# A change to a kernel

A Trainium2 kernel in raw Bass for eight cores. Each change is traced through the code before it is run; then its result is given, and at the end why.

## The inputs

From the reference program:

~~~python
kernel_name = 'mk_prb_d1_jaxref_1024_f3efc2'
def setup_inputs(seed: int = 0):
    np.random.seed(seed)
    _w = jnp.asarray
    def _L0_attn_setup():
        import jax, jax.numpy as jnp
        import numpy as np
        NUM_HEADS = 16
        DIM = 1024
        HARMONICS = 32
        B, L = (2, 2048)
        def holo_linear(x, basis, phase, amp):
            resonance = jnp.einsum('bli,hi->blh', x, basis)
            w = amp * jnp.cos(phase)
            return jnp.einsum('blh,oh->blo', resonance, w)
        key = jax.random.key(seed)
        ks = jax.random.split(key, 13)
        two_pi = 2.0 * np.pi
        def make_proj(k0, k1):
            basis = jax.random.normal(k0, (HARMONICS, DIM), dtype=jnp.float32)
            basis = basis / jnp.linalg.norm(basis, axis=1, keepdims=True)
            phase = jax.random.normal(k1, (DIM, HARMONICS), dtype=jnp.float32) * two_pi
            amp = jnp.ones((DIM, HARMONICS), dtype=jnp.float32) / HARMONICS
            return (basis, phase, amp)
        x = jax.random.normal(ks[0], (B, L, DIM), dtype=jnp.float32)
        bq, pq, aq = make_proj(ks[1], ks[2])
        bk, pk, ak = make_proj(ks[3], ks[4])
        bv, pv, av = make_proj(ks[5], ks[6])
        bo, po, ao = make_proj(ks[7], ks[8])
        return {'x': x, 'basis_q': bq, 'phase_q': pq, 'amp_q': aq, 'basis_k': bk, 'phase_k': pk, 'amp_k': ak, 'basis_v': bv, 'phase_v': pv, 'amp_v': av, 'basis_o': bo, 'phase_o': po, 'amp_o': ao}
    _L0_attn_in = _L0_attn_setup()
    def _L0_ffn_setup():
        import jax, jax.numpy as jnp
        import numpy as np
        B, S, D = (1, 2048, 1024)
        E, K, F = (8, 2, 1408)
        NS = 2
        SCALE = 2.5
        def _swiglu_mlp(x, wg, wu, wd):
            return jax.nn.silu(x @ wg) * (x @ wu) @ wd
        key = jax.random.key(seed)
        ks = jax.random.split(key, 8)
        s = 0.02
        return {'hidden_states': jax.random.normal(ks[0], (B, S, D), jnp.float32), 'gate_w': jax.random.normal(ks[1], (E, D), jnp.float32) * s, 'w_gate': jax.random.normal(ks[2], (E, D, F), jnp.float32) * s, 'w_up': jax.random.normal(ks[3], (E, D, F), jnp.float32) * s, 'w_down': jax.random.normal(ks[4], (E, F, D), jnp.float32) * s, 'sw_gate': jax.random.normal(ks[5], (D, F * NS), jnp.float32) * s, 'sw_up': jax.random.normal(ks[6], (D, F * NS), jnp.float32) * s, 'sw_down': jax.random.normal(ks[7], (F * NS, D), jnp.float32) * s}
    _L0_ffn_in = _L0_ffn_setup()
    _d = {
        "L0_attn_x": _L0_attn_in["x"],
        "L0_attn_basis_q": _L0_attn_in["basis_q"],
        "L0_attn_phase_q": _L0_attn_in["phase_q"],
        "L0_attn_amp_q": _L0_attn_in["amp_q"],
        "L0_attn_basis_k": _L0_attn_in["basis_k"],
        "L0_attn_phase_k": _L0_attn_in["phase_k"],
        "L0_attn_amp_k": _L0_attn_in["amp_k"],
        "L0_attn_basis_v": _L0_attn_in["basis_v"],
        "L0_attn_phase_v": _L0_attn_in["phase_v"],
        "L0_attn_amp_v": _L0_attn_in["amp_v"],
        "L0_attn_basis_o": _L0_attn_in["basis_o"],
        "L0_attn_phase_o": _L0_attn_in["phase_o"],
        "L0_attn_amp_o": _L0_attn_in["amp_o"],
        "L0_ffn_gate_w": _L0_ffn_in["gate_w"],
        "L0_ffn_w_gate": _L0_ffn_in["w_gate"],
        "L0_ffn_w_up": _L0_ffn_in["w_up"],
        "L0_ffn_w_down": _L0_ffn_in["w_down"],
        "L0_ffn_sw_gate": _L0_ffn_in["sw_gate"],
        "L0_ffn_sw_up": _L0_ffn_in["sw_up"],
        "L0_ffn_sw_down": _L0_ffn_in["sw_down"],
    }
    _x0 = _d["L0_attn_x"]
    _d["L0_attn_x"] = jax.random.normal(jax.random.fold_in(jax.random.key(seed), 1), (8, 2048, 1024), dtype=_x0.dtype)
    del _x0
    return _d
~~~

## The kernel

This version passes the check below. Parts that the changes do not touch are left out, as marked.

~~~python
import numpy as np
from contextlib import ExitStack
import concourse.bass as bass
import concourse.mybir as mybir
from concourse.bass_utils import run_bass_kernel_spmd
F32 = mybir.dt.float32
BF16 = mybir.dt.bfloat16
I32 = mybir.dt.int32
AF = mybir.ActivationFunctionType
ALU = mybir.AluOpType
AX = mybir.AxisListType.X
T = 2048
D = 1024
NC8 = 8
NT = 16
NTG = 4
NHEAD = 16
HARM = 32
# ... lines 19 to 21 left out
NFS = 22
NHID = NMOE + NFS
GSZ = 4
BIG = 100.0
EPS_LN = 1e-5
TWO_PI = 6.283185307179586
# ... lines 28 to 34 stand in the diff
NG = NHEAD // 4
# ... lines 36 to 51 stand in the diff
def build_nc():
    nc = bass.Bass("TRN2", target_bir_lowering=False)
    x_h = nc.dram_tensor("x", [T, D], F32, kind="ExternalInput")
    par_h = nc.dram_tensor("par", [128, NPAR], F32, kind="ExternalInput")
    w_gate_h = nc.dram_tensor("w_gate", [E, D, 1408], F32, kind="ExternalInput")
    w_up_h = nc.dram_tensor("w_up", [E, D, 1408], F32, kind="ExternalInput")
    w_down_h = nc.dram_tensor("w_down", [E, 1408, D], F32, kind="ExternalInput")
    sw_gate_h = nc.dram_tensor("sw_gate", [D, 2816], F32, kind="ExternalInput")
    sw_up_h = nc.dram_tensor("sw_up", [D, 2816], F32, kind="ExternalInput")
    sw_down_h = nc.dram_tensor("sw_down", [2816, D], F32, kind="ExternalInput")
    out_h = nc.dram_tensor("out", [T, D], F32, kind="ExternalOutput")
    xn_d = nc.dram_tensor("xn_d", [T, D], BF16, kind="Internal")
    list_d = nc.dram_tensor("list_d", [128 * 128, 2], F32, kind="Internal")
    def sb(name, shape, dtype, stack, side=None):
        if side is None:
            return stack.enter_context(nc.sbuf_tensor(name, shape, dtype))
        return stack.enter_context(nc.sbuf_tensor(name, shape, dtype, side=side))
    def pt(name, shape, dtype, stack):
        return stack.enter_context(nc.psum_tensor(name, shape, dtype))
    so = ExitStack()
    ident_bf = sb("ident_bf", [128, 128], BF16, so)
    ident_f = sb("ident_f", [128, 128], F32, so)
# ... lines 74 to 76 left out
    triu = sb("triu", [128, 128], BF16, so)
    ones_sq = sb("ones_sq", [128, 128], BF16, so)
    slot_addr = sb("slot_addr", [128, 128], I32, so)
    slot_ent = sb("slot_ent", [128, 256], F32, so)
# ... lines 81 to 146 stand in the diff
    p_q = [pt(f"p_q{b}", [128, 512], F32, st1p) for b in range(2)]
# ... lines 148 to 182 stand in the diff
    xgT0 = [sb(f"xgT0_{b}", [128, D], BF16, st5) for b in range(2)]
    xgT1 = [sb(f"xgT1_{b}", [128, D], BF16, st5) for b in range(2)]
    silu = [sb(f"silu{b}", [128, 512], BF16, st5) for b in range(2)]
    g_tm = [sb(f"g_tm{b}", [128, 1408], BF16, st5) for b in range(2)]
    gT = [sb(f"gT{b}", [128, 1408], BF16, st5) for b in range(2)]
# ... lines 188 to 195 stand in the diff
    p_u = [pt(f"p_u{b}", [128, 512], F32, st5p) for b in range(2)]
    p_y = [pt(f"p_y{b}", [128, 512], F32, st5p) for b in range(2)]
    p_gt = pt("p_gt", [128, 1024], BF16, st5p)
# ... lines 199 to 202 left out
    def v3(th):
        return th.ap().rearrange("p (i e) -> p i e", e=8)
    def b3(th16):
# ... lines 206 to 212 stand in the diff
            if t + 1 < MT:
                with eng.If_cmp(count, t + 1, "IS_GT"):
                    go(t + 1)
# ... lines 216 to 225 left out
    def slot_col(th, e, t, w=1):
        return th[:, (e * MT + t) * w:(e * MT + t + 1) * w]
    def weight_piece(e, j):
        b = e % 2
        if j < 4:
            dst, src = (weg[b], w_gate_h) if j < 2 else (weu[b], w_up_h)
            c0 = (j % 2) * 4
            return (dst.ap()[:, c0 * 1408:(c0 + 4) * 1408].rearrange("p (c f) -> p c f", c=4),
                    src[e, c0 * 128:(c0 + 4) * 128, :].rearrange("(c p) f -> p c f", p=128))
# ... lines 235 to 246 stand in the diff
        for half in range(2):
            if half == 1:
                te.wait_ge(S["t_m"], 1)
            r0 = 64 * half
# ... lines 251 to 256 left out
            for h in range(half, NHEAD, 2):
                c, q = h // 2, 32 * (h % 4)
                mm = te.matmul(p_g8[1][q:q + 32, (h // 4) * 128:(h // 4 + 1) * 128],
                               w_bf[r0:r0 + 64, 512 + c * 32:512 + (c + 1) * 32],
                               baso4[r0:r0 + 64, c * 128:(c + 1) * 128], start=True, stop=True)
            mm.then_inc(S["t_m"], 1)
        def logits_and_v(i):
# ... lines 264 to 272 left out
            for c in range(NC8):
                mm = te.matmul(p_g8[i % 2][:, 0:8], xnl_t[i % 2][:, c * 128:(c + 1) * 128],
                               rhs48[:, c * 48:c * 48 + 8], start=False, stop=(c == NC8 - 1))
            mm.then_inc(S["t_g8"], 1)
        def project(tg):
            if tg >= 1:
                te.wait_ge(S["v_qp"], 2 * tg)
            for c in range(NC8):
                mm = te.matmul(p_q[0][:, :], bask4[:, c * 128:(c + 1) * 128], fm(xnh_fm, c, tg),
# ... lines 282 to 299 left out
        for i in range(NT):
# ... lines 301 to 311 left out
            for c in range(NC8):
                mm = te.transpose(p_tl[b][:, c * 128:(c + 1) * 128],
# ... lines 314 to 323 left out
        for k in range(2):
            mm = te.transpose(p_g8[0][0:1, k * 128:(k + 1) * 128], cm2[:, k:k + 1], ident_f[:])
        mm.then_inc(S["t_cm"], 1)
# ... lines 327 to 330 left out
        te.wait_ge(S["a_qp"], 2 * NTG)
        def scores(s):
            qb, g, kc, pr = STEPS[s]
            if s >= 2:
                te.wait_ge(S["a_exp"], s - 1)
            for j in range(2):
                r0 = 32 * (2 * pr + j)
                mm = te.matmul(p_s[pr][:, j * 512:(j + 1) * 512],
                               resk4[r0:r0 + 32, kc * 128:(kc + 1) * 128],
                               qp[r0:r0 + 32, g * T + qb * 512:g * T + qb * 512 + 512],
                               start=True, stop=True)
            mm.then_inc(S["t_st"], 1)
        def weighted_values(s):
# ... lines 344 to 433 stand in the diff
                                  ident_bf[:])
            mm.then_inc(done, 1)
        te.wait_ge(S["d_g0"], 16)
        x_transposes(p_gt, xg0, S["t_x0"])
        for e in range(E):
            b = e % 2
            k0 = e * MT
            def tile(t):
                k = k0 + t
                if t == 0:
                    te.wait_ge(S["dwe0"] if b == 0 else S["dwe1"], 96 * (e // 2 + 1))
# ... lines 445 to 449 left out
                def gate_up(blk):
                    n = 3 * k + blk
                    f0, fn = FBLK[blk]
                    if n >= 2:
                        te.wait_ge(S["a_si"], max(n - 1, 3 * k0))
                    for c in range(NC8):
                        mm = te.matmul(p_g[n % 2][:, 0:fn], xT[:, c * 128:(c + 1) * 128],
# ... lines 457 to 461 left out
                    for c in range(NC8):
                        mm = te.matmul(p_u[n % 2][:, 0:fn], xT[:, c * 128:(c + 1) * 128],
# ... lines 464 to 466 left out
                def g_transposes(blk, bank):
                    te.wait_ge(S["v_g"], 3 * k + blk + 1)
                    f0, fn = FBLK[blk]
# ... lines 470 to 519 left out
    def vector_program(v, S):
        own = 0
        def chain(inst):
            nonlocal own
            own += 1
            inst.then_inc(S["v_self"], 1)
# ... lines 526 to 575 left out
        for dst, c0 in ((bask4, C_BK), (baso4, C_BO)):
# ... lines 577 to 582 left out
        v.tensor_copy(rhs_v[:, :, 8:16],
                      gwd.ap().rearrange("p (c h) -> p c h", c=NC8)).then_inc(S["v_params"], 1)
        v.wait_ge(S["a_sin"], 1)
        v.tensor_tensor(w_bf[:], cw_f[:], par[:, C_AM:C_AM + 1024],
                        ALU.mult).then_inc(S["v_w"], 1)
        stats(0)
        rstd_nbias(0)
# ... lines 590 to 595 stand in the diff
                            bass.AP(p_g8[i % 2], 0, [[512, 128], [1, 8], [8, 2]]), AX, ALU.add)
            v.tensor_copy(resv[:, i * HARM:(i + 1) * HARM],
                          p_g8[i % 2][:, 16:48]).then_inc(S["v_lg"], 1)
        def project_out(tg):
            v.wait_ge(S["t_k"], tg + 1)
            v.tensor_copy(resk4[:, tg * 512:(tg + 1) * 512], p_q[0][:, :]).then_inc(S["v_k"], 1)
# ... lines 602 to 623 left out
            v.tensor_copy(xnh_tm[b][:], xn_f[b][:]).then_inc(S["v_xnh"], 1)
# ... lines 625 to 709 left out
        v.wait_ge(S["v_self"], own)
        chain(v.tensor_tensor(comb_all[:], mk1[:], mk2[:], ALU.add))
        v.wait_ge(S["v_self"], own)
# ... lines 713 to 720 stand in the diff
        chain(v.tensor_single_scalar(nrow_i[:], nrow[:], 127.0, ALU.add))
        v.wait_ge(S["v_self"], own)
        chain(v.tensor_tensor(v3(spos), v3(spos),
# ... lines 724 to 727 left out
        v.tensor_single_scalar(ntile[:], nrow_i[:], 1, ALU.max).then_inc(S["v_nt"], 1)
# ... lines 729 to 739 left out
        v.wait_ge(S["v_self"], own)
        chain(v.tensor_tensor(rank[:], rank[:], spos[:], ALU.add))
        v.wait_ge(S["v_self"], own)
# ... lines 743 to 802 stand in the diff
            def tile(t):
                k = k0 + t
                def glu(blk):
                    n = 3 * k + blk
                    f0, fn = FBLK[blk]
# ... lines 808 to 811 left out
                    v.scalar_tensor_tensor(g_tm[k % 2][:, f0:f0 + fn], silu[n % 2][:, 0:fn],
                                           list_sb[:, 2 * k + 1:2 * k + 2],
                                           p_u[n % 2][:, 0:fn],
                                           ALU.mult, ALU.mult).then_inc(S["v_g"], 1)
                def g_copy(blk, bank):
                    f0, fn = FBLK[blk]
# ... lines 818 to 840 left out
    def scalar_program(s, S):
# ... lines 842 to 872 left out
        for i in range(NT):
# ... lines 874 to 876 left out
            s.wait_ge(S["v_nb"], i + 1)
            if i >= 2:
                s.wait_ge(S["v_xnl"], i - 1)
            s.activation(xn_f[b][:], x_tm[i % 4][:], AF.Identity, scale=rstd[b][:],
                         bias=nbias[b][:]).then_inc(S["a_xn"], 1)
# ... lines 882 to 888 left out
        s.activation(s_all[:], s_all[:], AF.Exp).then_inc(S["a_exps"], 1)
        s.wait_ge(S["v_bias"], 1)
        for k in range(NSTEP):
            s.wait_ge(S["t_st"], k + 1)
            if k >= 4:
# ... lines 894 to 911 stand in the diff
            k0 = e * MT
            def tile(t):
                k = k0 + t
                for blk, (f0, fn) in enumerate(FBLK):
# ... lines 916 to 919 left out
                    s.activation(silu[n % 2][:, 0:fn], p_g[n % 2][:, 0:fn],
                                 AF.Silu).then_inc(S["a_si"], 1)
# ... lines 922 to 943 left out
    def gpsimd_program(g, S):
        g.iota(iota2d[:, :], [[1, 128]], channel_multiplier=-1,
               allow_small_or_imprecise_dtypes=True).then_inc(S["g_iota"], 1)
        g.iota(v3(idxB_all), [[0, 16], [1, 8]], base=int(BIG), channel_multiplier=0,
               allow_small_or_imprecise_dtypes=True).then_inc(S["g_iota"], 1)
        g.iota(v3(tokid), [[128, 16], [0, 8]], channel_multiplier=1,
# ... lines 950 to 989 stand in the diff
            k0 = e * MT
            landed = S["dwe1"] if e % 2 == 0 else S["dwe0"]
            def load_next(t):
                if e + 1 < E:
                    for j in WPIECES[t]:
                        dst, src = weight_piece(e + 1, j)
                        g.dma_start(dst, src).then_inc(landed, 16)
            def tile(t):
# ... lines 998 to 1019 left out
                g.indirect_dma_start(
                    out_h[:, :], bass.IndirectOffsetOnAxis(ap=slot_col(tok_idx, e, t), axis=0),
                    y_sb[k % 2][:, :], None, compute_op=ALU.add).then_inc(S[f"d_sc_{e}"], 16)
# ... lines 1023 to 1028 left out
    def sync_program(sy, S):
        for i in range(4):
            sy.dma_start(x_tm[i][:, :], x_h[i * 128:(i + 1) * 128, :]).then_inc(S[f"dx{i}"], 16)
        for i in range(NT):
            sy.wait_ge(S["v_xnh"], i + 1)
            sy.dma_start(xn_d[i * 128:(i + 1) * 128, :], xnh_tm[i % 2][:, :]
                         ).then_inc(S[f"dxn{i % 2}"], 16)
            if i + 4 < NT:
                sy.wait_ge(S["a_xn"], i + 1)
                sy.dma_start(x_tm[i % 4][:, :], x_h[(i + 4) * 128:(i + 5) * 128, :]
                             ).then_inc(S[f"dx{i % 4}"], 16)
# ... lines 1040 to 1052 stand in the diff
            sy.dma_start(out_h[i * 128:(i + 1) * 128, :], o4[b][:, :]
                         ).then_inc(S["doa"] if b == 0 else S["dob"], 16)
        sy.wait_ge(S["doa"], 16 * (NT // 2))
        sy.wait_ge(S["dob"], 16 * (NT // 2))
    with ExitStack() as st_sem:
        S = {nm: st_sem.enter_context(nc.semaphore(nm)) for nm in SEM_NAMES}
# ... lines 1059 to 1099 left out
~~~

## The check

Each version is built for the chip and then run in the instruction-level simulator with its race detector on. The run must end, and the outputs must be finite and agree with the reference within bounds. A version can fail by a data race, a semaphore race, a deadlock, NaN or inf, wrong values, a read of memory that it has not written, or a refusal by the build. The simulator fills memory that was never written with NaN and refuses most reads of bytes that still belong to an earlier tile.

## Change 1, to the kernel above

~~~diff
--- before.py
+++ after.py
@@ -28,7 +28,6 @@
 HALF_PI = 1.5707963267948966
 INV_2PI = 1.0 / TWO_PI
 PI_LO = 3.1415925
-GROUPS = [list(range(g, min(g + GSZ, NFS))) for g in range(0, NFS, GSZ)]
 FBLK = ((0, 512), (512, 512), (1024, 384))
 MT = NT
 WPIECES = ((0, 1), (2, 3), (4,), (5,))
@@ -36,16 +35,24 @@
 STEPS = [(qb, g, kc, pr) for qb in range(NTG) for g in range(NG)
          for kc in range(NT) for pr in range(2)]
 NSTEP = len(STEPS)
+NUNIT = NFS * NTG
+FILL0, FILL1 = 30, 500
+WDA = 8
+def blocks_done(s):
+    return max(0, min(4 * NUNIT, (s + 1 - FILL0) * 4 * NUNIT // (FILL1 - FILL0)))
+def units_at(s, part):
+    return [q // 4 for q in range(blocks_done(s - 1), blocks_done(s)) if q % 4 == part]
 C_BQ, C_BK, C_BV, C_BO, C_GW, C_PH, C_AM, NPAR = 0, 256, 512, 768, 1024, 1088, 2112, 3136
 SEM_NAMES = (
     "g_iota", "d_par", "v_self", "v_const", "v_cwred", "a_sin", "v_params", "v_w",
-    "t_m", "v_m", "dx0", "dx1", "dx2", "dx3", "v_bn", "a_sd", "v_nb", "a_xn", "v_xnh", "v_xnl", "dxn0", "dxn1",
+    "t_m", "v_m", "dx0", "dx1", "dx2", "dx3", "v_bn", "a_sd", "v_nb", "a_xn", "v_xnh", "v_xnl",
+    "dxn0", "dxn1",
     "t_th", "t_tl", "a_fm", "a_xl", "t_g8", "v_lg", "t_k", "v_k", "t_rq", "a_rq",
     "t_qp", "v_qp", "a_qp", "v_cm", "t_cm", "v_mval", "t_bb", "v_bias",
     "v_sub", "a_exps", "v_comb", "v_mask", "t_rk", "v_addr", "v_nt", "d_ls", "d_list", "v_idx",
-    "t_st", "a_exp", "t_pv", "v_pvs", "v_rn", "t_ro", "a_ro", "t_ao", "v_acc",
-    "dxa", "dxb", "dwa", "dwb", "t_xg", "t_xu", "a_silu", "v_gu",
-    "t_dn", "v_add", "t_o", "v_o", "doa", "dob",
+    "t_st", "a_exp", "t_pv", "v_pv", "v_rn", "t_ro", "a_ro",
+    "dws0", "dws1", "dwd", "t_xg", "a_th", "v_h", "t_xu", "v_gl",
+    "dxa", "dxb", "t_dn", "v_o", "doa", "dob",
     "t_g", "t_u", "t_gt", "t_x0", "t_x1", "t_y", "a_si", "a_x0", "a_x1", "a_y",
     "v_g", "v_gt", "v_y", "d_g0", "g_scd", "dwe0", "dwe1",
 ) + tuple(f"d_g1_{e}" for e in range(8)) + tuple(f"d_sc_{e}" for e in range(8))
@@ -81,66 +88,58 @@
     list_sb = sb("list_sb", [128, 256], F32, so)
     tok_idx = sb("tok_idx", [128, 128], I32, so)
     ntile = sb("ntile", [128, 8], I32, so)
-    st_x = ExitStack()
-    xnh_fm = sb("xnh_fm", [128, NC8 * T], BF16, st_x)
-    st_a = ExitStack()
-    qp = sb("qp", [128, NG * T], BF16, st_a)
-    resk4 = sb("resk4", [128, T], BF16, st_a)
-    resv = sb("resv", [128, NT * HARM], BF16, st_a)
-    w_bf = sb("w_bf", [128, 4 * 256], BF16, st_a)
-    w_am = sb("w_am", [32, 512], BF16, st_a)
-    gt4 = sb("gt4", [128, NG * 128], BF16, st_a)
-    basq = sb("basq", [128, NC8 * HARM], BF16, st_a)
-    bask4 = sb("bask4", [128, NC8 * 128], BF16, st_a)
-    baso4 = sb("baso4", [128, NC8 * 128], BF16, st_a)
-    rhs48 = sb("rhs48", [128, NC8 * 48], BF16, st_a)
-    p_sb = [sb(f"p_sb{b}", [128, 1024], BF16, st_a) for b in range(4)]
-    pvs = [sb(f"pvs{b}", [128, 512], F32, st_a) for b in range(2)]
-    rz = sb("rz", [128, 512], F32, st_a)
-    reso4 = sb("reso4", [128, T], BF16, st_a)
+    w_bd = sb("w_bd", [128, D], BF16, so)
+    reso4 = sb("reso4", [128, T], BF16, so)
     st1 = ExitStack()
-    par = sb("par_sb", [128, NPAR], F32, st1, side="right")
-    iota2d = sb("iota2d", [128, 128], F32, st1, side="right")
-    cw_t = sb("cw_t", [128, 1024], F32, st1, side="right")
-    cw_k = sb("cw_k", [128, 1024], I32, st1, side="right")
-    cw_f = sb("cw_f", [128, 1024], F32, st1, side="right")
-    gwd = sb("gwd", [128, 64], F32, st1, side="right")
-    x_tm = [sb(f"x_tm{b}", [128, D], F32, st1, side="right") for b in range(4)]
-    xn_f = [sb(f"xn_f{b}", [128, D], F32, st1, side="right") for b in range(2)]
-    xnh_tm = [sb(f"xnh_tm{b}", [128, D], BF16, st1, side="right") for b in range(2)]
-    xnl_tm = [sb(f"xnl_tm{b}", [128, D], BF16, st1, side="right") for b in range(2)]
-    xnl_t = [sb(f"xnl_t{b}", [128, D], BF16, st1, side="right") for b in range(2)]
-    bst = [sb(f"bst{b}", [128, 12], F32, st1, side="right") for b in range(2)]
-    mv = [sb(f"mv{b}", [128, 2], F32, st1, side="right") for b in range(2)]
-    std = [sb(f"std{b}", [128, 1], F32, st1, side="right") for b in range(2)]
-    rstd = [sb(f"rstd{b}", [128, 1], F32, st1, side="right") for b in range(2)]
-    nbias = [sb(f"nbias{b}", [128, 1], F32, st1, side="right") for b in range(2)]
-    resq = [sb(f"resq{b}", [HARM, 512], BF16, st1, side="right") for b in range(2)]
-    colmax = sb("colmax", [128, 8], F32, st1, side="right")
-    cm2 = sb("cm2", [128, 2], F32, st1, side="right")
-    mrow = sb("mrow", [1, 4], F32, st1, side="right")
-    mval = sb("mval", [1, 1], BF16, st1, side="right")
-    lg_all = sb("lg_all", [128, 128], F32, st1, side="right")
-    s_all = sb("s_all", [128, 128], F32, st1, side="right")
-    eq_all = sb("eq_all", [128, 128], F32, st1, side="right")
-    mk1 = sb("mk1", [128, 128], F32, st1, side="right")
-    mk2 = sb("mk2", [128, 128], F32, st1, side="right")
-    idxB_all = sb("idxB_all", [128, 128], F32, st1, side="right")
-    m16 = sb("m16", [128, 16], F32, st1, side="right")
-    m2_16 = sb("m2_16", [128, 16], F32, st1, side="right")
-    z16 = sb("z16", [128, 16], F32, st1, side="right")
-    rw16 = sb("rw16", [128, 16], F32, st1, side="right")
+    sb("scratch_gap", [128, 2 * T], BF16, st1)
+    w_bf = sb("w_bf", [128, 4 * 256], BF16, st1)
+    w_am = sb("w_am", [32, 512], BF16, st1)
+    basq = sb("basq", [128, NC8 * HARM], BF16, st1)
+    bask4 = sb("bask4", [128, NC8 * 128], BF16, st1)
+    baso4 = sb("baso4", [128, NC8 * 128], BF16, st1)
+    rhs48 = sb("rhs48", [128, NC8 * 48], BF16, st1)
+    par = sb("par_sb", [128, NPAR], F32, st1)
+    iota2d = sb("iota2d", [128, 128], F32, st1)
+    cw_t = sb("cw_t", [128, 1024], F32, st1)
+    cw_k = sb("cw_k", [128, 1024], I32, st1)
+    cw_f = sb("cw_f", [128, 1024], F32, st1)
+    gwd = sb("gwd", [128, 64], F32, st1)
+    x_tm = [sb(f"x_tm{b}", [128, D], F32, st1) for b in range(4)]
+    xn_f = [sb(f"xn_f{b}", [128, D], F32, st1) for b in range(2)]
+    xnh_tm = [sb(f"xnh_tm{b}", [128, D], BF16, st1) for b in range(2)]
+    xnl_tm = [sb(f"xnl_tm{b}", [128, D], BF16, st1) for b in range(2)]
+    xnl_t = [sb(f"xnl_t{b}", [128, D], BF16, st1) for b in range(2)]
+    bst = [sb(f"bst{b}", [128, 12], F32, st1) for b in range(2)]
+    mv = [sb(f"mv{b}", [128, 2], F32, st1) for b in range(2)]
+    std = [sb(f"std{b}", [128, 1], F32, st1) for b in range(2)]
+    rstd = [sb(f"rstd{b}", [128, 1], F32, st1) for b in range(2)]
+    nbias = [sb(f"nbias{b}", [128, 1], F32, st1) for b in range(2)]
+    resq = [sb(f"resq{b}", [HARM, 512], BF16, st1) for b in range(2)]
+    colmax = sb("colmax", [128, 8], F32, st1)
+    cm2 = sb("cm2", [128, 2], F32, st1)
+    mrow = sb("mrow", [1, 4], F32, st1)
+    mval = sb("mval", [1, 1], BF16, st1)
+    lg_all = sb("lg_all", [128, 128], F32, st1)
+    s_all = sb("s_all", [128, 128], F32, st1)
+    eq_all = sb("eq_all", [128, 128], F32, st1)
+    mk1 = sb("mk1", [128, 128], F32, st1)
+    mk2 = sb("mk2", [128, 128], F32, st1)
+    idxB_all = sb("idxB_all", [128, 128], F32, st1)
+    m16 = sb("m16", [128, 16], F32, st1)
+    m2_16 = sb("m2_16", [128, 16], F32, st1)
+    z16 = sb("z16", [128, 16], F32, st1)
+    rw16 = sb("rw16", [128, 16], F32, st1)
     tmp_all, comb_all, a16 = eq_all, lg_all, z16
-    msk = sb("msk", [128, 128], BF16, st1, side="right")
-    cum = sb("cum", [128, 136], BF16, st1, side="right")
-    rank = sb("rank", [128, 128], F32, st1, side="right")
-    nrow = sb("nrow", [128, 8], F32, st1, side="right")
-    nrow_i = sb("nrow_i", [128, 8], I32, st1, side="right")
-    tokid = sb("tokid", [128, 128], F32, st1, side="right")
-    spos = sb("spos", [128, 128], F32, st1, side="right")
-    spos_i = sb("spos_i", [128, 128], I32, st1, side="right")
-    stile = sb("stile", [128, 128], I32, st1, side="right")
-    eoff = sb("eoff", [128, 128], F32, st1, side="right")
+    msk = sb("msk", [128, 128], BF16, st1)
+    cum = sb("cum", [128, 136], BF16, st1)
+    rank = sb("rank", [128, 128], F32, st1)
+    nrow = sb("nrow", [128, 8], F32, st1)
+    nrow_i = sb("nrow_i", [128, 8], I32, st1)
+    tokid = sb("tokid", [128, 128], F32, st1)
+    spos = sb("spos", [128, 128], F32, st1)
+    spos_i = sb("spos_i", [128, 128], I32, st1)
+    stile = sb("stile", [128, 128], I32, st1)
+    eoff = sb("eoff", [128, 128], F32, st1)
     st1p = ExitStack()
     p_th = [pt(f"p_th{b}", [128, 1024], BF16, st1p) for b in range(2)]
     p_tl = [pt(f"p_tl{b}", [128, 1024], BF16, st1p) for b in range(2)]
@@ -148,35 +147,43 @@
     p_g8 = [pt(f"p_g8{b}", [128, 512], F32, st1p) for b in range(2)]
     st1p.close()
     st1.close()
+    st_g = ExitStack()
+    g_all = sb("g_all", [128, NFS * T], BF16, st_g)
+    wd_a = sb("wd_a", [128, WDA * D], BF16, st_g)
+    st_x = ExitStack()
+    xnh_fm = sb("xnh_fm", [128, NC8 * T], BF16, st_x)
+    st_x.close()
+    wd_b = sb("wd_b", [128, (NFS - WDA) * D], BF16, st_g)
+    sb("wd_rest", [128, NC8 * T - (NFS - WDA) * D], BF16, st_g)
+    st_w = ExitStack()
+    ws_g = [sb(f"ws_g{b}", [128, NC8 * 256], BF16, st_w) for b in range(2)]
+    ws_u = [sb(f"ws_u{b}", [128, NC8 * 256], BF16, st_w) for b in range(2)]
+    st_a = ExitStack()
+    qp = sb("qp", [128, NG * T], BF16, st_a)
+    resk4 = sb("resk4", [128, T], BF16, st_a)
+    resv = sb("resv", [128, NT * HARM], BF16, st_a)
+    gt4 = sb("gt4", [128, NG * 128], BF16, st_a)
+    p_sb = [sb(f"p_sb{b}", [128, 1024], BF16, st_a) for b in range(4)]
+    r_sb = sb("r_sb", [128, 512], F32, st_a)
+    z_sb = sb("z_sb", [128, 512], F32, st_a)
+    rz = sb("rz", [128, 512], F32, st_a)
+    th = [sb(f"th{b}", [128, 512], F32, st_a) for b in range(2)]
+    hg = [sb(f"hg{b}", [128, 512], F32, st_a) for b in range(2)]
     st2p = ExitStack()
     p_s = [pt(f"p_s{b}", [128, 1024], F32, st2p) for b in range(2)]
     p_pv = [pt(f"p_pv{b}", [128, 512], F32, st2p) for b in range(2)]
-    p_rk = [pt(f"p_rk{b}", [128, 512], F32, st2p) for b in range(2)]
+    p_f = [pt(f"p_f{b}", [128, 512], F32, st2p) for b in range(2)]
     st2p.close()
-    st_acc = ExitStack()
-    acc = sb("acc", [128, NC8 * T], F32, st_acc, side="right")
     st_a.close()
-    st3 = ExitStack()
-    wgbuf = [sb(f"wgbuf{b}", [128, GSZ * 1024], BF16, st3) for b in range(2)]
-    wubuf = [sb(f"wubuf{b}", [128, GSZ * 1024], BF16, st3) for b in range(2)]
-    wdbuf = [sb(f"wdbuf{b}", [128, GSZ * 1024], BF16, st3) for b in range(2)]
-    gbuf = [sb(f"gbuf{b}", [128, GSZ * T], BF16, st3) for b in range(2)]
-    sgt = [sb(f"sgt{b}", [128, 512], BF16, st3) for b in range(2)]
-    st3p = ExitStack()
-    p_xg = pt("p_xg", [128, 512], F32, st3p)
-    p_xu = pt("p_xu", [128, 512], F32, st3p)
-    p_d = [pt(f"p_d{b}", [128, 512], F32, st3p) for b in range(2)]
-    st3p.close()
-    st3.close()
+    st_w.close()
     st4 = ExitStack()
-    x4 = [sb(f"x4_{b}", [128, D], F32, st4, side="right") for b in range(2)]
-    o4 = [sb(f"o4_{b}", [128, D], F32, st4, side="right") for b in range(2)]
+    x4 = [sb(f"x4_{b}", [128, D], F32, st4) for b in range(2)]
+    o4 = [sb(f"o4_{b}", [128, D], F32, st4) for b in range(2)]
     st4p = ExitStack()
-    p_o = [pt(f"p_o{b}", [128, 512], F32, st4p) for b in range(2)]
+    p_o = [pt(f"p_o{b}", [128, 1024], F32, st4p) for b in range(2)]
     st4p.close()
     st4.close()
-    st_acc.close()
-    st_x.close()
+    st_g.close()
     st5 = ExitStack()
     xg0 = sb("xg0", [128, D], BF16, st5)
     xg1 = [sb(f"xg1_{b}", [128, D], BF16, st5) for b in range(2)]
@@ -188,8 +195,9 @@
     y_sb = [sb(f"y_sb{b}", [128, D], F32, st5) for b in range(2)]
     weg, weu, wed = [], [], []
     for b in range(2):
-        weg.append(sb(f"weg{b}", [128, NC8 * 1408], BF16, st5))
-        weu.append(sb(f"weu{b}", [128, NC8 * 1408], BF16, st5))
+        side = "right" if b == 0 else None
+        weg.append(sb(f"weg{b}", [128, NC8 * 1408], BF16, st5, side=side))
+        weu.append(sb(f"weu{b}", [128, NC8 * 1408], BF16, st5, side=side))
         wed.append(sb(f"wed{b}", [128, NFM * D], BF16, st5))
     st5p = ExitStack()
     p_g = [pt(f"p_g{b}", [128, 512], F32, st5p) for b in range(2)]
@@ -206,7 +214,6 @@
         return bass.AP(th16, 0, [[16, 128], [1, 16], [0, 8]])
     def fm(th, c, tg):
         return th[:, c * T + tg * 512: c * T + tg * 512 + 512]
-    N_ACC = NC8 * NTG
     def expert_tiles(eng, count, tile, rest):
         def go(t):
             tile(t)
@@ -235,12 +242,8 @@
         f0, f1 = (0, 6) if j == 4 else (6, NFM)
         return (wed[b].ap()[:, f0 * D:f1 * D].rearrange("p (c f) -> p c f", c=f1 - f0),
                 w_down_h[e, f0 * 128:f1 * 128, :].rearrange("(c p) f -> p c f", p=128))
-    def chunk_srcs(fi):
-        return (sw_gate_h[:, fi * 128:(fi + 1) * 128],
-                sw_up_h[:, fi * 128:(fi + 1) * 128],
-                sw_down_h[fi * 128:(fi + 1) * 128, :])
-    def weights_landed(gi):
-        return sum(3 * len(GROUPS[k]) * 16 for k in range(gi % 2, gi + 1, 2))
+    def wd_chunk(f):
+        return (wd_a, f * D) if f < WDA else (wd_b, (f - WDA) * D)
     def tensor_program(te, S):
         te.wait_ge(S["v_w"], 1)
         te.wait_ge(S["v_params"], 1)
@@ -344,90 +347,87 @@
             qb, g, kc, pr = STEPS[s]
             te.wait_ge(S["a_exp"], s + 1)
             if kc == 0 and s >= 32:
-                te.wait_ge(S["v_pvs"], 2 * (s // 32 - 1) + pr + 1)
+                te.wait_ge(S["v_pv"], 4 * (s // 32 - 1) + 2 * pr + 2)
             for j in range(2):
-                te.matmul(p_pv[pr][32 * j:32 * j + 32, :], resv[:, kc * HARM:(kc + 1) * HARM],
+                q = 64 * pr + 32 * j
+                te.matmul(p_pv[pr][q:q + 32, :], resv[:, kc * HARM:(kc + 1) * HARM],
                           p_sb[s % 4][:, j * 512:(j + 1) * 512],
                           start=(kc == 0), stop=(kc == NT - 1))
             for j in range(2):
-                mm = te.matmul(p_pv[pr][64 + 32 * j:96 + 32 * j, :], ones_sq[:, 0:32],
+                q = 64 - 64 * pr + 32 * j
+                mm = te.matmul(p_pv[pr][q:q + 32, :], ones_sq[:, 0:32],
                                p_sb[s % 4][:, j * 512:(j + 1) * 512],
                                start=(kc == 0), stop=(kc == NT - 1))
             mm.then_inc(S["t_pv"], 1)
+        def gate_up_block(q):
+            m, part = q // 4, q % 4
+            f, tg = m // NTG, m % NTG
+            b, f0 = (f // 2) % 2, (f % 2) * 128
+            if part == 0:
+                if m % 8 == 0:
+                    te.wait_ge(S[f"dws{b}"], 32 * (f // 4 + 1))
+                if m >= 1:
+                    te.wait_ge(S["v_h"], m)
+            elif part == 2 and m >= 1:
+                te.wait_ge(S["v_gl"], m)
+            ws = ws_g if part < 2 else ws_u
+            for c in range(4 * (part % 2), 4 * (part % 2) + 4):
+                mm = te.matmul(p_f[part // 2][:, :],
+                               ws[b][:, c * 256 + f0:c * 256 + f0 + 128], fm(xnh_fm, c, tg),
+                               start=(c == 0), stop=(c == NC8 - 1))
+            if part == 1:
+                mm.then_inc(S["t_xg"], 1)
+            elif part == 3:
+                mm.then_inc(S["t_xu"], 1)
         for s in range(NSTEP + 2):
             if s < NSTEP:
                 scores(s)
             if s >= 2:
                 weighted_values(s - 2)
-            if s == 28:
+            if s == FILL0 - 2:
                 te.wait_ge(S["v_mask"], 1)
-                te.matmul(p_rk[0][:, 0:128], triu[:], msk[:], start=True, stop=False)
-                te.matmul(p_rk[0][:, 0:128], ones_sq[:], cum[:, 0:128],
+                te.matmul(p_f[0][:, 0:128], triu[:], msk[:], start=True, stop=False)
+                te.matmul(p_f[0][:, 0:128], ones_sq[:], cum[:, 0:128],
                           start=False, stop=True).then_inc(S["t_rk"], 1)
-                te.matmul(p_rk[1][:, 0:8], ones_sq[:], cum[:, 128:136],
+                te.matmul(p_f[1][:, 0:8], ones_sq[:], cum[:, 128:136],
                           start=True, stop=True).then_inc(S["t_rk"], 1)
-        te.wait_ge(S["v_rn"], 2 * NTG * NG)
+            if s == FILL0 - 1:
+                te.wait_ge(S["v_nt"], 1)
+            for q in range(blocks_done(s - 1), blocks_done(s)):
+                gate_up_block(q)
         for tg in range(NTG):
-            if tg >= 2:
-                te.wait_ge(S["a_ro"], tg - 1)
+            if tg == 0:
+                te.wait_ge(S["v_pv"], 4 * NTG * NG)
+            else:
+                te.wait_ge(S["a_ro"], tg)
+            te.wait_ge(S["v_rn"], NG * (tg + 1))
             for g in range(NG):
-                mm = te.matmul(p_s[tg % 2][:, 0:512], gt4[:, g * 128:(g + 1) * 128],
+                mm = te.matmul(p_pv[0][:, :], gt4[:, g * 128:(g + 1) * 128],
                                qp[:, g * T + tg * 512:g * T + tg * 512 + 512],
                                start=(g == 0), stop=(g == NG - 1))
             mm.then_inc(S["t_ro"], 1)
-        te.wait_ge(S["a_ro"], NTG)
-        for n in range(N_ACC):
-            c8, tg = n // NTG, n % NTG
-            r0 = 32 * (c8 // 2)
-            if n >= 2:
-                te.wait_ge(S["v_acc"], n - 1)
-            te.matmul(p_pv[n % 2][:, :],
-                      w_bf[r0:r0 + 32, 768 + (c8 % 2) * 128:768 + (c8 % 2) * 128 + 128],
-                      reso4[r0:r0 + 32, tg * 512: tg * 512 + 512],
-                      start=True, stop=True).then_inc(S["t_ao"], 1)
-        te.wait_ge(S["v_acc"], N_ACC)
-        nd = 0
-        for gi, grp in enumerate(GROUPS):
-            buf = gi % 2
-            te.wait_ge(S["dwa"] if buf == 0 else S["dwb"], weights_landed(gi))
-            for loc, h in enumerate(grp):
-                for tg in range(NTG):
-                    m = h * NTG + tg
-                    if m >= 1:
-                        te.wait_ge(S["a_silu"], m)
-                    for c in range(NC8):
-                        lo = loc * 1024 + c * 128
-                        mm = te.matmul(p_xg[:, :], wgbuf[buf][:, lo:lo + 128], fm(xnh_fm, c, tg),
-                                       start=(c == 0), stop=(c == NC8 - 1))
-                    mm.then_inc(S["t_xg"], 1)
-                    if m >= 1:
-                        te.wait_ge(S["v_gu"], m)
-                    for c in range(NC8):
-                        lo = loc * 1024 + c * 128
-                        mm = te.matmul(p_xu[:, :], wubuf[buf][:, lo:lo + 128], fm(xnh_fm, c, tg),
-                                       start=(c == 0), stop=(c == NC8 - 1))
-                    mm.then_inc(S["t_xu"], 1)
-            for tg in range(NTG):
-                te.wait_ge(S["v_gu"], grp[-1] * NTG + tg + 1)
-                for dc in range(NC8):
-                    if nd >= 2:
-                        te.wait_ge(S["v_add"], nd - 1)
-                    for li in range(len(grp)):
-                        lo = li * 1024 + dc * 128
-                        mm = te.matmul(p_d[nd % 2][:, :], wdbuf[buf][:, lo:lo + 128],
-                                       gbuf[buf][:, li * T + tg * 512: li * T + tg * 512 + 512],
-                                       start=(li == 0), stop=(li == len(grp) - 1))
-                    mm.then_inc(S["t_dn"], 1)
-                    nd += 1
-        te.wait_ge(S["v_add"], nd)
-        for n in range(NT * NC8):
-            i, c8 = n // NC8, n % NC8
-            if n >= 2:
-                te.wait_ge(S["v_o"], n - 1)
-            te.transpose(p_o[n % 2][:, 0:128], acc[:, c8 * T + i * 128: c8 * T + i * 128 + 128],
-                         ident_f[:]).then_inc(S["t_o"], 1)
+        te.wait_ge(S["dwd"], 16)
+        for i in range(NT):
+            if i >= 2:
+                te.wait_ge(S["v_o"], i - 1)
+            for f in range(NFS):
+                if i == 0 and f == WDA:
+                    te.wait_ge(S["dwd"], 48)
+                wd, off = wd_chunk(f)
+                for half in range(2):
+                    te.matmul(p_o[i % 2][:, half * 512:half * 512 + 512],
+                              g_all[:, f * T + i * 128:f * T + i * 128 + 128],
+                              wd[:, off + half * 512:off + half * 512 + 512],
+                              start=(f == 0), stop=False)
+            if i % 4 == 0:
+                te.wait_ge(S["a_ro"], i // 4 + 1)
+            for half in range(2):
+                mm = te.matmul(p_o[i % 2][:, half * 512:half * 512 + 512],
+                               reso4[:, i * 128:(i + 1) * 128],
+                               w_bd[:, half * 512:half * 512 + 512], start=False, stop=True)
+            mm.then_inc(S["t_dn"], 1)
         counts = tile_counts(te)
-        te.wait_ge(S["v_o"], NT * NC8)
+        te.wait_ge(S["v_o"], NT)
         def x_transposes(bank, src, done):
             for c in range(NC8):
                 mm = te.transpose(bank[:, c * 128:(c + 1) * 128], src[:, c * 128:(c + 1) * 128],
@@ -590,6 +590,11 @@
         v.wait_ge(S["t_m"], 2)
         v.tensor_copy(w_am[:], p_g8[0][0:32, :]).then_inc(S["v_m"], 1)
         v.tensor_copy(gt4[:], p_g8[1][:, :]).then_inc(S["v_m"], 1)
+        chain(v.memset(w_bd[:], 0.0))
+        v.wait_ge(S["v_self"], own)
+        for a in range(4):
+            chain(v.tensor_copy(w_bd[32 * a:32 * a + 32, a * 256:(a + 1) * 256],
+                                w_bf[32 * a:32 * a + 32, 768:1024]))
         def logits_out(i):
             v.wait_ge(S["t_g8"], i + 1)
             v.tensor_reduce(lg_all[:, i * 8:(i + 1) * 8],
@@ -713,8 +718,8 @@
         v.tensor_tensor(slot_ent.ap().rearrange("p (i e w) -> p i e w", e=8, w=2)[:, :, :, 1],
                         v3(comb_all), b3(rw16), ALU.mult).then_inc(S["v_comb"], 1)
         v.wait_ge(S["t_rk"], 2)
-        chain(v.tensor_copy(rank[:], p_rk[0][:, 0:128]))
-        chain(v.tensor_copy(nrow[:], p_rk[1][:, 0:8]))
+        chain(v.tensor_copy(rank[:], p_f[0][:, 0:128]))
+        chain(v.tensor_copy(nrow[:], p_f[1][:, 0:8]))
         v.wait_ge(S["v_self"], own)
         v.wait_ge(S["g_iota"], 4)
         chain(v.tensor_tensor(spos[:], tokid[:], rank[:], ALU.subtract))
@@ -743,60 +748,66 @@
         chain(v.tensor_tensor(slot_addr[:], rank[:], eoff[:], ALU.add))
         v.tensor_copy(slot_ent.ap().rearrange("p (i w) -> p i w", w=2)[:, :, 0],
                       tokid[:]).then_inc(S["v_addr"], 1)
-        for n in range(2 * NTG * NG):
-            qg, pr = n // 2, n % 2
-            qb, g = qg // NG, qg % NG
+        def swish(m):
+            b = m % 2
+            v.wait_ge(S["a_th"], m + 1)
+            if m >= 2:
+                v.wait_ge(S["v_gl"], m - 1)
+            v.scalar_tensor_tensor(hg[b][:], th[b][:], 1.0, p_f[0][:, :], ALU.add,
+                                   ALU.mult).then_inc(S["v_h"], 1)
+        def swiglu(m):
+            b, f, tg = m % 2, m // NTG, m % NTG
+            v.wait_ge(S["t_xu"], m + 1)
+            v.wait_ge(S["v_h"], m + 1)
+            v.scalar_tensor_tensor(g_all[:, f * T + tg * 512:f * T + tg * 512 + 512], hg[b][:],
+                                   0.5, p_f[1][:, :], ALU.mult,
+                                   ALU.mult).then_inc(S["v_gl"], 1)
+        def take_pair(n, pr):
             r0 = 64 * pr
-            v.wait_ge(S["t_pv"], 32 * qg + 31 + pr)
-            if n >= 2:
-                v.wait_ge(S["v_rn"], n - 1)
-            v.tensor_copy(pvs[pr][:], p_pv[pr][:, :]).then_inc(S["v_pvs"], 1)
-            v.wait_ge(S["v_pvs"], n + 1)
+            v.wait_ge(S["t_pv"], 32 * n + 31 + pr)
             if n >= 1:
                 v.wait_ge(S["v_rn"], n)
-            chain(v.reciprocal(rz[0:64, :], pvs[pr][64:128, :]))
+            v.tensor_copy(r_sb[r0:r0 + 64, :], p_pv[pr][r0:r0 + 64, :]).then_inc(S["v_pv"], 1)
+            v.tensor_copy(z_sb[r0:r0 + 64, :],
+                          p_pv[pr][64 - r0:128 - r0, :]).then_inc(S["v_pv"], 1)
+        def invert(n, part):
+            v.wait_ge(S["v_pv"], 4 * n + 4)
+            if n >= 1:
+                v.wait_ge(S["v_rn"], n)
+            chain(v.reciprocal(rz[:, part * 128:part * 128 + 128],
+                               z_sb[:, part * 128:part * 128 + 128]))
+        def normalise(n):
+            qb, g = n // NG, n % NG
             v.wait_ge(S["v_self"], own)
-            v.wait_ge(S["t_pv"], 32 * qg + 32)
-            v.tensor_tensor(qp[r0:r0 + 64, g * T + qb * 512:g * T + qb * 512 + 512],
-                            pvs[pr][0:64, :], rz[0:64, :], ALU.mult).then_inc(S["v_rn"], 1)
+            v.wait_ge(S["t_pv"], 32 * n + 32)
+            v.tensor_tensor(qp[:, g * T + qb * 512:g * T + qb * 512 + 512], r_sb[:], rz[:],
+                            ALU.mult).then_inc(S["v_rn"], 1)
+        v.wait_ge(S["dxn0"], 128)
+        v.wait_ge(S["dxn1"], 128)
+        for s in range(NSTEP + 8):
+            n, k = (s - 32) // 32, (s - 32) % 32
+            if n >= 0:
+                if k < 2:
+                    take_pair(n, k)
+                elif k < 6:
+                    invert(n, k - 2)
+                elif k == 6:
+                    normalise(n)
+            if s < NSTEP:
+                for m in units_at(s, 1):
+                    swish(m)
+                for m in units_at(s, 3):
+                    swiglu(m)
         v.wait_ge(S["d_list"], 16)
         v.tensor_copy(tok_idx[:], list_sb.ap().rearrange("p (i w) -> p i w", w=2)[:, :, 0]
                       ).then_inc(S["v_idx"], 1)
-        for n in range(N_ACC):
-            c8, tg = n // NTG, n % NTG
-            v.wait_ge(S["t_ao"], n + 1)
-            v.tensor_copy(fm(acc, c8, tg), p_pv[n % 2][:, :]).then_inc(S["v_acc"], 1)
-        nd = 0
-        for gi, grp in enumerate(GROUPS):
-            buf = gi % 2
-            for loc, h in enumerate(grp):
-                for tg in range(NTG):
-                    m = h * NTG + tg
-                    gs = gbuf[buf][:, loc * T + tg * 512: loc * T + tg * 512 + 512]
-                    v.wait_ge(S["t_xu"], m + 1)
-                    v.wait_ge(S["a_silu"], m + 1)
-                    v.tensor_tensor(gs, sgt[m % 2][:], p_xu[:, :],
-                                    ALU.mult).then_inc(S["v_gu"], 1)
-            for tg in range(NTG):
-                for dc in range(NC8):
-                    v.wait_ge(S["t_dn"], nd + 1)
-                    if nd >= N_ACC:
-                        v.wait_ge(S["v_add"], nd - N_ACC + 1)
-                    else:
-                        v.wait_ge(S["v_acc"], N_ACC)
-                    v.tensor_tensor(fm(acc, dc, tg), fm(acc, dc, tg), p_d[nd % 2][:, :],
-                                    ALU.add).then_inc(S["v_add"], 1)
-                    nd += 1
-        for n in range(NT * NC8):
-            i, c8 = n // NC8, n % NC8
+        for i in range(NT):
             b = i % 2
-            v.wait_ge(S["t_o"], n + 1)
-            if c8 == 0:
-                v.wait_ge(S["dxa"] if b == 0 else S["dxb"], 16 * (i // 2 + 1))
-                if i >= 2:
-                    v.wait_ge(S["doa"] if b == 0 else S["dob"], 16 * (i // 2))
-            v.tensor_tensor(o4[b][:, c8 * 128:(c8 + 1) * 128], x4[b][:, c8 * 128:(c8 + 1) * 128],
-                            p_o[n % 2][:, 0:128], ALU.add).then_inc(S["v_o"], 1)
+            v.wait_ge(S["dxa"] if b == 0 else S["dxb"], 16 * (i // 2 + 1))
+            if i >= 2:
+                v.wait_ge(S["doa"] if b == 0 else S["dob"], 16 * (i // 2))
+            v.wait_ge(S["t_dn"], i + 1)
+            v.tensor_tensor(o4[b][:], x4[b][:], p_o[b][:, :], ALU.add).then_inc(S["v_o"], 1)
         counts = tile_counts(v)
         for e in range(E):
             k0 = e * MT
@@ -894,18 +905,19 @@
                 s.wait_ge(S["t_pv"], k - 3)
             s.activation(p_sb[k % 4][:], p_s[k % 2][:, :], AF.Exp,
                          scale=0.125, bias=bias128[:]).then_inc(S["a_exp"], 1)
+            for m in units_at(k, 1):
+                s.wait_ge(S["t_xg"], m + 1)
+                if m >= 2:
+                    s.wait_ge(S["v_h"], m - 1)
+                s.activation(th[m % 2][:], p_f[0][:, :], AF.Tanh,
+                             scale=0.5).then_inc(S["a_th"], 1)
         for tg in range(NTG):
             s.wait_ge(S["t_ro"], tg + 1)
-            s.activation(reso4[:, tg * 512: tg * 512 + 512], p_s[tg % 2][:, 0:512],
+            s.activation(reso4[:, tg * 512: tg * 512 + 512], p_pv[0][:, :],
                          AF.Copy).then_inc(S["a_ro"], 1)
-        for m in range(NFS * NTG):
-            s.wait_ge(S["t_xg"], m + 1)
-            if m >= 2:
-                s.wait_ge(S["v_gu"], m - 1)
-            s.activation(sgt[m % 2][:], p_xg[:, :], AF.Silu).then_inc(S["a_silu"], 1)
         s.wait_ge(S["v_nt"], 1)
         counts = tile_counts(s)
-        s.wait_ge(S["v_o"], NT * NC8)
+        s.wait_ge(S["v_o"], NT)
         s.wait_ge(S["t_x0"], 1)
         s.activation(xgT0[0][:], p_gt[:, :], AF.Copy).then_inc(S["a_x0"], 1)
         for e in range(E):
@@ -950,40 +962,52 @@
                allow_small_or_imprecise_dtypes=True).then_inc(S["g_iota"], 1)
         g.iota(v3(eoff), [[0, 16], [16, 8]], channel_multiplier=0,
                allow_small_or_imprecise_dtypes=True).then_inc(S["g_iota"], 1)
+        def load_pair(p):
+            b = p % 2
+            for ws, src in ((ws_g[b], sw_gate_h), (ws_u[b], sw_up_h)):
+                g.dma_start(ws.ap().rearrange("p (c f) -> p c f", c=NC8),
+                            src[:, p * 256:(p + 1) * 256].rearrange("(c p) f -> p c f", p=128)
+                            ).then_inc(S[f"dws{b}"], 16)
+        def load_down(dst, f0, f1):
+            g.dma_start(dst.rearrange("p (c f) -> p c f", c=f1 - f0),
+                        sw_down_h[f0 * 128:f1 * 128, :].rearrange("(c p) f -> p c f", p=128)
+                        ).then_inc(S["dwd"], 16)
+        def scatter_slots(j0, j1):
+            for j in range(j0, j1):
+                g.indirect_dma_start(list_d[:, :],
+                                     bass.IndirectOffsetOnAxis(ap=slot_addr[:, j:j + 1], axis=0),
+                                     slot_ent[:, 2 * j:2 * j + 2], None).then_inc(S["d_ls"], 16)
+        load_pair(0)
+        load_pair(1)
+        load_down(wd_a[:, :], 0, WDA)
         g.wait_ge(S["v_addr"], 1)
         g.wait_ge(S["v_comb"], 1)
-        for j in range(128):
-            g.indirect_dma_start(list_d[:, :],
-                                 bass.IndirectOffsetOnAxis(ap=slot_addr[:, j:j + 1], axis=0),
-                                 slot_ent[:, 2 * j:2 * j + 2], None).then_inc(S["d_ls"], 16)
-        for gi, grp in enumerate(GROUPS):
-            buf = gi % 2
-            landed = S["dwa"] if buf == 0 else S["dwb"]
-            if gi < 2:
-                g.wait_ge(S["v_acc"], N_ACC)
-            else:
-                g.wait_ge(S["t_dn"], NTG * NC8 * (gi - 1))
-            for loc, h in enumerate(grp):
-                sg, su, sd = chunk_srcs(h)
-                lo = loc * 1024
-                g.dma_start(wgbuf[buf].ap()[:, lo:lo + 1024].rearrange("p (c f) -> p c f", c=NC8),
-                            sg.rearrange("(c p) f -> p c f", p=128)).then_inc(landed, 16)
-                g.dma_start(wubuf[buf].ap()[:, lo:lo + 1024].rearrange("p (c f) -> p c f", c=NC8),
-                            su.rearrange("(c p) f -> p c f", p=128)).then_inc(landed, 16)
-                g.dma_start(wdbuf[buf][:, lo:lo + 1024], sd).then_inc(landed, 16)
-        g.wait_ge(S["t_dn"], NTG * NC8 * len(GROUPS))
-        g.wait_ge(S["v_add"], NTG * NC8 * len(GROUPS))
+        scatter_slots(0, 32)
+        for p in range(2, NFS // 2):
+            g.wait_ge(S["t_xu"], 8 * (p - 1))
+            load_pair(p)
+            if p < 5:
+                scatter_slots(32 * (p - 1), 32 * p)
+        g.wait_ge(S["t_xu"], NUNIT)
+        load_down(wd_b[:, 0:7 * D], WDA, WDA + 7)
+        load_down(wd_b[:, 7 * D:14 * D], WDA + 7, NFS)
+        g.wait_ge(S["v_rn"], NTG * NG)
+        g.wait_ge(S["t_ro"], NTG)
+        for j in range(4):
+            dst, src = weight_piece(0, j)
+            g.dma_start(dst, src).then_inc(S["dwe0"], 16)
+        g.wait_ge(S["t_dn"], NT)
         g.wait_ge(S["v_idx"], 1)
         g.wait_ge(S["dxn0"], 128)
         g.wait_ge(S["dxn1"], 128)
         g.indirect_dma_start(xg0[:, :], None, xn_d[:, :],
                              bass.IndirectOffsetOnAxis(ap=slot_col(tok_idx, 0, 0), axis=0)
                              ).then_inc(S["d_g0"], 16)
-        for j in range(6):
+        for j in (4, 5):
             dst, src = weight_piece(0, j)
             g.dma_start(dst, src).then_inc(S["dwe0"], 16)
         counts = tile_counts(g)
-        g.wait_ge(S["t_o"], NT * NC8)
+        g.wait_ge(S["v_o"], NT)
         g.wait_ge(S["doa"], 128)
         g.wait_ge(S["dob"], 128)
         for e in range(E):
@@ -1040,13 +1064,13 @@
         sy.wait_ge(S["d_ls"], 128 * 16)
         sy.dma_start(list_sb[:, :], list_d.ap().rearrange("(p r) w -> p (r w)", p=128)
                      ).then_inc(S["d_list"], 16)
-        sy.wait_ge(S["v_acc"], N_ACC)
+        sy.wait_ge(S["t_xu"], NUNIT)
         for i in range(2):
             sy.dma_start(x4[i][:, :], x_h[i * 128:(i + 1) * 128, :]
                          ).then_inc(S["dxa"] if i == 0 else S["dxb"], 16)
         for i in range(NT):
             b = i % 2
-            sy.wait_ge(S["v_o"], NC8 * (i + 1))
+            sy.wait_ge(S["v_o"], i + 1)
             if i + 2 < NT:
                 sy.dma_start(x4[b][:, :], x_h[(i + 2) * 128:(i + 3) * 128, :]
                              ).then_inc(S["dxa"] if b == 0 else S["dxb"], 16)
~~~

### Trace

1. The hunks in order.
- Constants: `GROUPS` goes; `NUNIT` = 88, `FILL0, FILL1`, `WDA`, `blocks_done` and `units_at` come. The semaphore names change, with `dws0`, `dws1` and `dwd` new.
- SBUF: `w_bd` is new in `so` and `reso4` moves there; `st1` moves left behind `scratch_gap`; `g_all`, `wd_a`, `xnh_fm`, `wd_b`, `ws_*` and `st_a` are laid out anew; `p_f` replaces `p_rk`; `weg0`/`weu0` go right.
- Tensor: ones rows swap place for `pr` = 1; gate/up blocks run inside the score loop; the down projection is token-major in `p_o`.
- Vector: `w_bd` build, `swish`, `swiglu`, `take_pair`, `invert`, `normalise`, final add.
- Scalar: `Tanh` inside the exp loop, `reso4` from `p_pv[0]`.
- GpSimd: `load_pair`, `load_down`, split slot scatters, early `dwe0` pieces. Sync: new waits.

2. Space. `st_g` holds `g_all` 90112 + `wd_a` 16384 + `xnh_fm` 32768 + `ws` 16384 + `st_a` (16384+4096+1024+1024+8192+2048·3+4096+4096 = 45056) = 200704 bytes. Printed `so` tensors come to 256+512+256+256+512+1024+1024+512+32+2048+4096 = 10528. The sum is 211232 against about 212,800. Lines 74 to 76 are left out and have about 1,600 bytes of room. Nothing printed exceeds the limit.

3. Does `st1` spill past `g_all` into the early-loaded `wd_a`? Through `xnl_t` it reaches 79104. The small tiles, `resq`, six 512-byte tiles, `msk`, `cum`, `rank` and the five last 512-byte tiles end near 88.7 KB, under 90112. It does not.

4. Does `g_all` overwrite `st1` data in use? Units 0 to 7 (f = 0, 1) fill 8192 bytes, exactly `scratch_gap`. Unit 8 starts after `normalise(0)`, which has `v.wait_ge(S["v_self"], own)`. DMA reads of `xnh_tm` are closed by `v.wait_ge(S["dxn0"], 128)` and its twin. `w_bf` is read by the vector `w_bd` copies and early tensor matmuls; both precede unit 8. `tokid` lies under f = 21, much later. Closed.

5. `w_bd`: `v.memset`, wait, four copies of `w_bf[32a.., 768:1024]` to columns 256a. The old code used row group c8//2 and column half c8%2 for output block c8, so the block-diagonal form is equal. `w_bf` was published by `v_w`, and the vector wait on `t_m` 2 follows the tensor wait on it. Values agree.

6. Block schedule. `blocks_done(30)` = 352//470 = 0, `blocks_done(31)` = 1, `blocks_done(499)` = 352: at most one block per step, all done. At s = 28 the rank matmuls write `p_f`; at s = 29 the tensor engine waits `v_nt`, which follows the rank copies and a `v_self` wait. First reuse of `p_f` is safe.

7. `p_f[0]` for unit m waits `v_h` ≥ m, and `swish` itself waits `a_th`, so both readers are done. `p_f[1]` waits `v_gl` ≥ m. `th` is guarded by `v_h` ≥ m-1 and `hg` by `v_gl` ≥ m-1. (th+1)·g·0.5·u equals silu(g)·u.

8. Attention pairs. For n = 0: `take_pair(0,0)` at s = 32 waits `t_pv` 31, issued in tensor step 32; k = 1 waits 32, issued in step 33. Tensor step 34 needs `v_pv` 2, step 35 needs 4. For n = 15, `normalise` falls at s = 518, inside range(520). For `pr` = 1 the values sit at rows 64 to 127 and the sums at 0 to 63, matching `64 - r0:128 - r0`. `r_sb` and `rz` reuse waits `v_rn`. The vector waits name the same or an earlier tensor step and the tensor waits an earlier vector step, so no cycle.

9. `ws` buffers. Pair p waits `t_xu` ≥ 8(p-1), which ends pair p-2, and the tensor engine has by then taken `dws{b}` ≥ 32(p//2). So two pairs never share one count in flight; each wait takes the total issued so far. Closed.

10. Overlays. `wd_b` covers `xnh_fm` after `t_xu` 88. `x4`/`o4` are exactly the 16384 bytes of `ws`, also after 88. `weg0`+`weu0` are 45056 bytes at the top, no lower than the start of `st_a`, loaded after `v_rn` 16 and `t_ro` 4. `wed0` and `xg0` come after `t_dn` 16. Closed.

11. PSUM: 4+2+2 banks in `st2p`. `p_o` reuses the four `p_s` banks after every exp was waited. `p_pv[0]` is reused after `v_pv` 64, then after `a_ro`. Is the last `g_all` write (`v_gl` 88) waited? The tensor engine waits `v_rn` 16, whose instruction follows it on the vector queue. `logits_out` also leaves an uncounted reduce before the counted copy. The Trainium skill describes the vector queue as strict FIFO with a pipe drain. Closed on that.

12. `dwd`. GpSimd issues `load_down(wd_a[:, :], 0, WDA)` (+16) at its start, then after `g.wait_ge(S["t_xu"], NUNIT)` two more loads (+16 each) on the same semaphore. The tensor engine has `te.wait_ge(S["dwd"], 16)` before reading `wd_a`, and 48 before `wd_b`. Does anyone take 16 before the later two are issued? GpSimd has no wait on `dwd`. The tensor engine reaches its first `dwd` wait only after s = 513 and `t_ro` 4, while `t_xu` 88 is signalled at s = 499. So all three loads may be in flight when the wait for 16 stands open.

13. Does the queue order the increments? The Trainium skill (DMA page) says completion through one queue is not ordered, and that two DMAs in flight on one semaphore can fill a count before the first has landed. Eight engines' increments from `wd_b` and eight from `wd_a` also make 16. Other transfer waits do not meet this: `dws`, `dxa`, `doa` and `dwe0` always wait for the total issued so far, and `dx0..3` and `dxn0/1` are split per slot.

14. Could another wait cover `wd_a`? `d_ls` counts the slot scatters alone, and `dws` the weight pairs alone. Nothing orders the landing of `wd_a` before the `wd_b` loads. In time `wd_a` is long finished, so values would likely be right; the wait is still one that different increments can meet.

15. Remaining places. The final add reads one PSUM and one SBUF tensor, which is legal. The `dwe0` wait is for the full 96. `d_ls` is waited at its total.

16. Ranking: the only fault found is the partial wait on `dwd`, independent of data and present in every schedule as an unordered increment. It passes if the checker treats one queue's increments as ordered. The forecast is a semaphore race on `dwd` at the wait for 16.

Verdict before the run: it fails with a semaphore race (chance of passing: 36 in 100).

### Result

The version passed the check. It also gave the right result on a Trainium2 chip.

## Why change 1 passed

A near version failed with a data race:

~~~text
RaceCondition: Single-core race (core 0)
WRITE(g_all) without proper synchronization with prior op READ(xnh_tm0) that updates dxn0 to 128, but this WRITE only waited on dxn0 >= 112. The prior op is SDMA packets on HWDGE queue of SP (qSPDynamicHW) engines 0,1,2,3,4,5,6,7,8,9,10,11,12,13,14,15 (#30 on engine 0).
Prior Instruction I-34456 :  SP DMACopy out=[dt.bfloat16@xn_d_set+1835008:[[1024, 128], [1, 1024]]] in=[dt.bfloat16@xnh_tm0_set:[[1024, 128], [1, 1024]]] queue=qSPDynamicHW mode=Copy oob_is_err=True cce_op=AluOpType.bypass single_packet=False ant_dge_precooked=True  update:S[dxn0]+=16
[cut]
~~~

From that version to this one:

~~~diff
--- before.py
+++ after.py
@@ -783,4 +783,6 @@
             v.tensor_tensor(qp[:, g * T + qb * 512:g * T + qb * 512 + 512], r_sb[:], rz[:],
                             ALU.mult).then_inc(S["v_rn"], 1)
+        v.wait_ge(S["dxn0"], 128)
+        v.wait_ge(S["dxn1"], 128)
         for s in range(NSTEP + 8):
             n, k = (s - 32) // 32, (s - 32) % 32
~~~

The change packs the shared-expert output `g_all` over the closed `st1` region, which still holds `xnh_tm` when the last stores to `xn_d` may be in flight. By the printed sizes `xnh_tm0` spans bytes 66816 to 68864, inside the `f` = 16 slice of `g_all` (65536 to 69632). The writer is the vector engine in `swiglu`, the reader a DMA on the SP queue. Here a wait on the completion semaphore orders them: `v.wait_ge(S["dxn0"], 128)` and `v.wait_ge(S["dxn1"], 128)` before the loop.

The near version lacks these two lines. Its message names the pair: a write of `g_all` against the read of `xnh_tm0` that takes `dxn0` to 128, with only 112 waited. Offset 1835008 is 14·128·1024, so this is the store of `i` = 14, the eighth and last on `dxn0`. The 112 likely comes from the wait that frees `xnh_tm` for reuse. The rule is in the message; the DMA page agrees that the full count is the proof of completion.

The `dwd` wait for 16 also holds, as set out below.

The trace in hindsight. Steps 12 to 14 went wrong. Step 14 says "Nothing orders the landing of `wd_a` before the `wd_b` loads". It looked only at what `d_ls` and `dws` count. GpSimd issues `load_pair(2)` after `wd_a`, and the tensor engine waits `dws0` at 64, its full total, before unit 16. The DMA page says that all 16 engines post on a SWDGE transfer and that each increment is strongly ordered, after every earlier write from that engine. So `wd_a` and its 16 increments have landed by then. The `wd_b` loads wait for `t_xu` at `NUNIT`, which is later, so their increments cannot help meet the wait for 16. Step 13 cited the shared-semaphore hazard, but it needs both transfers in flight together. The passing version has no such fault.

Step 4 did close the real risk with the right lines.

To carry over. When a new buffer overlays one that a DMA reads, require the writer to wait for that DMA's full final count or for something that already proves it. Before calling a partial wait on a shared DMA semaphore a race, check whether a full wait on a later SWDGE transfer already proves that the first one landed before the others are issued.
